# A change to a kernel

A Trainium2 kernel in raw Bass. Each change is traced through the code before it is run; then its result is given, and at the end why.

## The kernel

This version passes the check below. Parts that the changes do not touch are left out, as marked.

~~~python
from contextlib import ExitStack
import concourse.bass as bass
from concourse import mybir
from concourse.alu_op_type import AluOpType as ALU
F32, BF16, I32 = mybir.dt.float32, mybir.dt.bfloat16, mybir.dt.int32
ACT = mybir.ActivationFunctionType
P = 128
N, E, D = 50000, 25000, 128
R, M, H = 50, 64, 4
C = M // H
EPS = 1e-5
G = 8
NB = -(-N // (P * G))
# ... lines 14 to 23 left out
W = T * P
EROW = 256
ER = EPAD // EROW
# ... lines 27 to 31 left out
    def slot(self, m):
        return self.c % m
# ... lines 34 to 49 left out
def after(eng, sem, b, lag=0, per=1, n=None):
    value = per * (b.n + 1 - lag)
    if isinstance(value, int):
        if value <= 0:
            return
        value = value if n is None else min(value, per * n)
    eng.wait_ge(sem, value)
def landed(eng, sems, b, per):
    eng.wait_ge(sems[b.slot(len(sems))], per * (b.turn(len(sems)) + 1))
def freed(eng, sems, b, per):
    value = per * b.turn(len(sems))
    if not (isinstance(value, int) and value == 0):
        eng.wait_ge(sems[b.slot(len(sems))], value)
# ... lines 63 to 65 left out
class Steps:
    def __init__(self, eng, sem, per):
        self.eng, self.sem, self.per = eng, sem, per
    def start(self, batch):
        self.batch, self.k = batch, 0
    def made(self, instruction):
        instruction.then_inc(self.sem, 1)
        self.k += 1
        self.eng.wait_ge(self.sem, self.batch * self.per + self.k)
    def end(self):
        assert self.k == self.per, (self.k, self.per)
def pass_semaphores(nc, ctx, prefix):
    made = []
    def sem(name):
        made.append(nc.alloc_semaphore(prefix + name))
        return made[-1]
# ... lines 82 to 86 left out
def carry(eng, sem):
    eng.sem_inc(sem, 1)
def over_tiles(row, tiles=G):
    return row.unsqueeze(1).broadcast_to([P, tiles, row.shape[-1]])
def over_width(cols, width=D):
    return cols.unsqueeze(2).broadcast_to([P, cols.shape[-1], width])
# ... lines 93 to 98 left out
        last = dve.bn_stats(stats[:, t, :], z[:, t, :])
# ... lines 100 to 104 left out
def prepare(nc, k, a):
    with ExitStack() as ctx:
        sb = lambda name, shape, dt=F32: ctx.enter_context(nc.sbuf_tensor(name, shape, dt))
        ps = lambda name, shape: ctx.enter_context(nc.psum_tensor(name, shape, F32))
        sem = pass_semaphores(nc, ctx, "")
# ... lines 110 to 116 left out
        part = sb("part", [ER, EROW], I32)
# ... lines 118 to 137 left out
        bank = [ps(f"turn_{i}", [P, 512]) for i in range(2)]
        mm = [ps(f"product_{i}", [P, 512]) for i in range(5)]
        block = ctx.enter_context(nc.Block())
        @block.sync
        def _(sp):
# ... lines 143 to 149 left out
            sp.dma_start(rows[:, 3, :], a["edge_weight"].rearrange("(r c) -> r c", c=EROW)).then_inc(idx_loaded, 16)
            sp.wait_ge(zero_made, 1)
            for s in range(0, NB, 7):
                sp.dma_start(k["agg"][s * P * G:(s + 7) * P * G, :].rearrange("(b p k) d -> p b (k d)", p=P, k=G),
                             k["zero"][:].unsqueeze(1).broadcast_to([P, 7, G * D])).then_inc(k["agg_zeroed"], 16)
            sp.wait_ge(rows_made, 1)
            sp.dma_start(k["keep_dram"].rearrange("(r c) -> r c", c=EROW), keep_r[:]).then_inc(keep_stored, 16)
            sp.wait_ge(keep_stored, 16)
            sp.dma_start(k["keep"][:], k["keep_dram"].partition_broadcast(P)).then_inc(keep_loaded, 16)
            sp.wait_ge(keep_loaded, 16)
            for s in range(0, NB, 7):
# ... lines 161 to 167 stand in the diff
        columns = [(k["b_pre_c"], a["L0_gnn_b_pre"]), (k["b1_c"], a["L0_gnn_b1"]), (k["gamma1_c"], a["L1_gnn_gamma"]),
                   (k["beta1_c"], a["L1_gnn_beta"]), (bskip_c, a["L2_gnn_b_skip"])]
        wide = [(k["b2_r"], a["L0_gnn_b2"]), (k["gamma0_r"], a["L0_gnn_gamma"]), (k["beta0_r"], a["L0_gnn_beta"]), (k["b_pre_r"], a["L0_gnn_b_pre"]),
                (k["b_l1_r"], a["L1_gnn_b"]), (k["b1_l3_r"], a["L3_gnn_b1"]), (k["b2_l3_r"], a["L3_gnn_b2"])]
        n_weights = len(weights) + len(columns) + 1 + 2
        @block.scalar
        def _(act):
            with nc.allow_non_contiguous_dma(reason="vectors of a few hundred bytes, once"):
                for tile, source in weights:
                    act.dma_start(tile if isinstance(tile, bass.AP) else tile[:], source).then_inc(w_loaded, 16)
                for tile, source in columns:
                    act.dma_start(tile[:], source.unsqueeze(1)).then_inc(w_loaded, 16)
# ... lines 180 to 183 left out
                for tile, source in wide:
                    act.dma_start(tile[:], source.partition_broadcast(P)).then_inc(wide_loaded, 16)
# ... lines 186 to 188 left out
        def _(pool):
            pool.memset(k["zero"][:], 0.0).then_inc(zero_made, 1)
            pool.memset(k["ident"][:], 0.0).then_inc(pool_steps, 1)
            pool.wait_ge(pool_steps, 1)
            pool.affine_select(out=k["ident"][:], in_=k["ident"][:], compare_op=ALU.not_equal, fill=1.0, base=0,
# ... lines 194 to 213 left out
        def bias_parts(dve, steps, out, row):
            w = row.shape[-1]
            steps.made(dve.tensor_copy(bias_hi[:, 0:w], row))
            steps.made(dve.tensor_tensor(bias_a[:, 0:w], row, bias_hi[:, 0:w], ALU.subtract))
            steps.made(dve.tensor_copy(bias_mid[:, 0:w], bias_a[:, 0:w]))
            steps.made(dve.tensor_tensor(bias_a[:, 0:w], bias_a[:, 0:w], bias_mid[:, 0:w], ALU.subtract))
            steps.made(dve.tensor_scalar(bias_b[:, 0:w], bias_hi[:, 0:w], k["ident"][:, 0:1], None, ALU.mult))
            steps.made(dve.scalar_tensor_tensor(bias_b[:, 0:w], bias_mid[:, 0:w], k["ident"][:, 1:2], bias_b[:, 0:w], ALU.mult, ALU.add))
            steps.made(dve.scalar_tensor_tensor(out, over_tiles(bias_a[:, 0:w], 4), k["ident"][:, 2:3], over_tiles(bias_b[:, 0:w], 4),
                                                ALU.mult, ALU.add))
        tables = [k["src_lo"], k["src_hi"], k["src_c"], k["weight_c"], k["dst_lo"], k["dst_hi"], k["last_c"]]
        @block.vector
        def _(dve):
# ... lines 227 to 245 left out
            dve.scalar_tensor_tensor(rows[:, 6, :], rows[:, 6, :], FAR, dst_f[:, 1:EROW + 1], ALU.mult, ALU.add).then_inc(rows_made, 1)
# ... lines 247 to 278 left out
            dve.tensor_copy(k["w_r"][:], mm[3][:, 0:M + 1])
            dve.tensor_copy(k["b_r"][:], mm[4][:, 0:M + 1])
# ... lines 281 to 288 left out
        def _(pe):
# ... lines 290 to 302 left out
            pe.transpose(mm[2][0:M, 0:M], wskip[:], k["ident"][0:M, 0:M]).then_inc(mul_done, 1)
# ... lines 304 to 313 left out
            pe.matmul(mm[4][:, 256:256 + D], lhs[:, 0, :], k["w2"][:], start=True, stop=True).then_inc(mul_done, 1)
def scatter_rows(pool, table, rows, indices, landed):
    for t in range(T):
        pool.indirect_dma_start(table, bass.IndirectOffsetOnAxis(indices[:, t:t + 1], 0), rows[:, t, :], None,
                                bounds_check=NPAD - 1, oob_is_err=False).then_inc(landed, 16)
def gather_rows(pool, rows, table, indices, landed):
    for t in range(T):
        pool.indirect_dma_start(rows[:, t, :], None, table,
                                bass.IndirectOffsetOnAxis(indices[:, t:t + 1], 0)).then_inc(landed, 16)
def edges_layer0(nc, k, a):
    with ExitStack() as ctx:
        sb = lambda name, shape, dt=F32: ctx.enter_context(nc.sbuf_tensor(name, shape, dt))
        ps = lambda name, shape: ctx.enter_context(nc.psum_tensor(name, shape, F32))
        sem = pass_semaphores(nc, ctx, "")
        index_ready, sindex_ready, turned, xt_ready, h_done, h_ready = map(sem, ("e0_index", "e0_sindex", "e0_turned", "e0_xt", "e0_h_done", "e0_h"))
        summed, r_done, r_ready, out_done, out_ready = map(sem, ("e0_summed", "e0_r_done", "e0_r", "e0_out_done", "e0_out"))
        hot_ready, hot_used, out_steps, degree_steps, counted, const = map(sem, ("e0_hot", "e0_hot_used", "e0_out_steps", "e0_degree_steps", "e0_counted", "e0_const"))
# ... lines 331 to 333 left out
        issued = sem("issued")
        gi, si = sb("gi", [P, 2, T], I32), sb("si", [P, 2, T], I32)
        rows = sb("rows0", [P, 2, T, D])
        xt, hs, agg, r1, out = (sb(x, [P, 2, W]) for x in ("xt", "hs", "aggs", "r1", "e0_rows_out"))
# ... lines 338 to 341 left out
        p_t, p_h, p_r, p_o = (ps(x, [P, W]) for x in ("p_t", "p_h", "p_r", "p_o"))
        p_count = [ps("p_count_src", [P, 512]), ps("p_count_dst", [P, 512])]
        block = ctx.enter_context(nc.Block())
        DEPTH = 4
# ... lines 346 to 366 left out
        def _(pe):
# ... lines 368 to 370 left out
            def step(at):
                if b := at(3):
# ... lines 373 to 375 left out
                    pe.matmul(p_r[:], k["w1"][:], agg[:, s, :], start=True, stop=True).then_inc(r_done, 1)
# ... lines 377 to 390 left out
                if b := at(2):
# ... lines 392 to 394 left out
                    pe.matmul(p_h[:], k["w_pre"][:], xt[:, s, :], start=True, stop=True).then_inc(h_done, 1)
# ... lines 396 to 408 left out
        def _(act):
            def step(at):
                if b := at(2):
# ... lines 412 to 414 left out
                    act.activation(xt[:, s, :], p_t[:], ACT.Copy).then_inc(xt_ready, 1)
                if b := at(3):
# ... lines 417 to 419 left out
                    act.activation(r1[:, s, :], p_r[:], ACT.Relu, bias=k["b1_c"][:]).then_inc(r_ready, 1)
                if b := at(2):
# ... lines 422 to 424 left out
                    act.activation(hs[:, s, :], p_h[:], ACT.Identity, bias=k["b_pre_c"][:]).then_inc(h_ready, 1)
# ... lines 426 to 430 left out
        def _(dve):
            out_steps_ = Steps(dve, out_steps, 1)
            dve.wait_ge(const, 1)
            def step(at):
# ... lines 435 to 442 left out
                if b := at(2):
# ... lines 444 to 447 left out
                    dve.tensor_tensor_scan(agg[:, s, :], k["keep"][:, bass.ds(b.n * W, W)], hs[:, s, :],
                                           agg[:, 1 - s, W - 1:W], ALU.mult, ALU.add).then_inc(summed, 1)
                if b := at(3):
# ... lines 451 to 456 left out
                    dve.scalar_tensor_tensor(tiles(out[:, s, :]), tiles(out[:, s, :]), 0.0, over_tiles(k["none0_r"][:], T),
                                             ALU.max, ALU.subtract).then_inc(out_ready, 1)
# ... lines 459 to 469 left out
            dve.tensor_scalar(deg[:, 1, :], p_count[1][:, 0:COLS], 1.0, None, ALU.add).then_inc(deg_ready, 1)
# ... lines 471 to 474 left out
            dve.tensor_tensor(k["sum_w"][:], k["dinv_src"][:], k["valid"][:], ALU.mult).then_inc(degree_steps, 1)
            dve.wait_ge(degree_steps, 3)
            dve.tensor_tensor(k["square_w"][:], k["sum_w"][:], k["sum_w"][:], ALU.mult)
def edges_sum(nc, k, name, source, weighted):
    with ExitStack() as ctx:
        sb = lambda n, shape, dt=F32: ctx.enter_context(nc.sbuf_tensor(name + n, shape, dt))
        ps = lambda n, shape: ctx.enter_context(nc.psum_tensor(name + n, shape, F32))
        sem = pass_semaphores(nc, ctx, name)
# ... lines 483 to 486 left out
        issued = sem("issued")
        gi, si = sb("gi", [P, 2, T], I32), sb("si", [P, 2, T], I32)
        rows = sb("rows", [P, 2, T, D])
        agg, out = sb("sums", [P, 2, W]), sb("out", [P, 2, W])
        p_t, p_o = [ps(f"p_t{i}", [P, W]) for i in range(2)], [ps(f"p_o{i}", [P, W]) for i in range(2)]
        block = ctx.enter_context(nc.Block())
        DEPTH = 4
# ... lines 494 to 565 left out
def edges_attention(nc, k, a):
    with ExitStack() as ctx:
        sb = lambda n, shape, dt=F32: ctx.enter_context(nc.sbuf_tensor("at_" + n, shape, dt))
        ps = lambda n, shape: ctx.enter_context(nc.psum_tensor("at_" + n, shape, F32))
        sem = pass_semaphores(nc, ctx, "at_")
# ... lines 571 to 575 left out
        U = 4
# ... lines 577 to 579 left out
        issued = sem("issued")
        pe_issued = sem("pe_issued")
# ... lines 582 to 596 left out
        DEPTH = 6
# ... lines 598 to 696 left out
        def _(dve):
            dve.wait_ge(const, 4)
            highest, outs = Steps(dve, max_steps, 4), Steps(dve, out_steps, 1)
            def step(at):
# ... lines 701 to 730 left out
                if b := at(4):
# ... lines 732 to 736 left out
                    dve.tensor_tensor_scan(den[:, s, :], change[:, s, 0, :], change[:, s, 1, :],
                                           den[:, 1 - s, W - 1:W], ALU.mult, ALU.add).then_inc(den_summed, 1)
                    after(dve, weighted, b)
                    after(dve, summed, b, lag=1)
                    dve.tensor_tensor_scan(acc[:, s, :], p_d[0:M, :], v_w[:, s, :],
                                           acc[:, 1 - s, W - 1:W], ALU.mult, ALU.add).then_inc(summed, 1)
                if b := at(2):
# ... lines 744 to 747 left out
                    dve.scalar_tensor_tensor(product[:, s, :], p_q[:], k["b_q"][:], vk[:, b.slot(U), :], ALU.add, ALU.mult).then_inc(product_ready, 1)
            pipeline(dve, EB, U, DEPTH, step)
class NodeInput:
    def __init__(self, sem, n_tables, slots, reads_x=False):
        self.sems = [sem(f"loaded{i}") for i in range(slots)]
        self.per, self.reads_x = 16 * n_tables, reads_x
    def landed(self, eng, b):
        s, turn = b.slot(len(self.sems)), b.turn(len(self.sems))
        more = 16 if self.reads_x and b.is_last(NB) else 0
        eng.wait_ge(self.sems[s], self.per * (turn + 1) + more)
    def load(self, sp, tile, table, b, width=D):
        sem = self.sems[b.slot(len(self.sems))]
# ... lines 760 to 765 left out
def nodes_layer0(nc, k, a):
    with ExitStack() as ctx:
        sb = lambda n, shape, dt=F32: ctx.enter_context(nc.sbuf_tensor("n0_" + n, shape, dt))
        ps = lambda n, shape: ctx.enter_context(nc.psum_tensor("n0_" + n, shape, F32))
        sem = pass_semaphores(nc, ctx, "n0_")
        x_turned, xt_ready, h_done, var1, root1, scale1, norm1, beta_done, gamma_done, res_ready = map(
            sem, ("x_turned", "xt_ready", "h_done", "var1", "root1", "scale1", "norm1", "beta_done", "gamma_done", "res_ready"))
        var2, root2, scale2, x1_ready, x1_turned, x1t_ready, y_done, hs_ready, steps1, steps2, norm_steps1, norm_steps2 = map(
            sem, ("var2", "root2", "scale2", "x1_ready", "x1_turned", "x1t_ready", "y_done", "hs_ready", "steps1", "steps2", "norm_steps1", "norm_steps2"))
        U = 4
        source = NodeInput(sem, 2, U, reads_x=True)
        x1_stored, hs_stored = ([sem(f"{n}{i}") for i in range(2)] for n in ("x1_stored", "hs_stored"))
        x, agg, z = (sb(n, [P, U, G, D]) for n in ("x", "agg", "z"))
        xt, x1, x1t, hs = (sb(n, [P, 2, G, D]) for n in ("xt", "x1", "x1t", "hs"))
# ... lines 780 to 783 left out
        p_x, p_h, p_x1, p_y = (ps(n, [P, G, D]) for n in ("p_x", "p_h", "p_x1", "p_y"))
        block = ctx.enter_context(nc.Block())
        DEPTH = 6
# ... lines 787 to 805 left out
        def _(pool):
            def step(at):
                if b := at(2):
                    u = b.slot(U)
                    after(pool, x_turned, b)
                    pool.tensor_tensor(x[:, u], x[:, u], over_tiles(k["beta0_r"][:]), ALU.add).then_inc(beta_done, 1)
                    after(pool, norm1, b)
                    pool.tensor_tensor(z[:, u], z[:, u], over_tiles(k["gamma0_r"][:]), ALU.mult).then_inc(gamma_done, 1)
                    after(pool, beta_done, b)
                    after(pool, gamma_done, b)
                    pool.tensor_tensor(z[:, u], z[:, u], x[:, u], ALU.add).then_inc(res_ready, 1)
            pipeline(pool, NB, U, DEPTH, step)
        @block.tensor
        def _(pe):
            def step(at):
                if b := at(6):
                    after(pe, x1t_ready, b)
                    after(pe, hs_ready, b, lag=1)
                    for t in range(G):
                        last = pe.matmul(p_y[:, t, :], x1t[:, b.slot(2), t, :], k["w_l1"][:], start=t % 4 == 0, stop=False,
                                         skip_group_check=True)
                    for c in range(2):
                        last = pe.matmul(p_y[:, 4 * c:4 * c + 4, :], k["ones_b"][:], k["bias_l1"][:], start=False, stop=True,
                                         skip_group_check=True)
# ... lines 830 to 836 left out
                if b := at(0):
# ... lines 838 to 841 left out
                    last.then_inc(x_turned, 1)
                if b := at(1):
                    after(pe, xt_ready, b)
                    after(pe, norm1, b, lag=1)
                    for t in range(G):
                        pe.matmul(p_h[:, t, :], xt[:, b.slot(2), t, :], k["w_pre"][:], start=t % 4 == 0, stop=False,
                                  skip_group_check=True)
                    for c in range(2):
                        pe.matmul(p_h[:, 4 * c:4 * c + 4, :], k["ident"][:], agg[:, b.slot(U), 4 * c:4 * c + 4, :], start=False, stop=False,
                                  skip_group_check=True)
                        last = pe.matmul(p_h[:, 4 * c:4 * c + 4, :], k["ones_b"][:], k["bias_h"][:], start=False, stop=True,
                                         skip_group_check=True)
# ... lines 854 to 856 left out
        def _(act):
            def step(at):
# ... lines 859 to 865 left out
                if b := at(5):
                    after(act, x1_turned, b)
                    after(act, y_done, b, lag=2)
                    act.activation(x1t[:, b.slot(2)], p_x1[:], ACT.Copy).then_inc(x1t_ready, 1)
                if b := at(0):
                    after(act, x_turned, b)
                    after(act, h_done, b, lag=2)
                    act.activation(xt[:, b.slot(2)], p_x[:], ACT.Copy).then_inc(xt_ready, 1)
# ... lines 874 to 881 left out
                if b := at(3):
                    s = b.slot(2)
                    after(act, var2, b)
                    act.activation(r2[:, s], mv2[:, s, :, 1], ACT.Sqrt, bias=k["eps"][:]).then_inc(root2, 1)
                if b := at(1):
                    s = b.slot(2)
                    after(act, var1, b)
                    act.activation(r1[:, s], mv1[:, s, :, 1], ACT.Sqrt, bias=k["eps"][:]).then_inc(root1, 1)
            pipeline(act, NB, U, DEPTH, step)
        @block.vector
        def _(dve):
            first, second = Steps(dve, steps1, 3), Steps(dve, steps2, 3)
            norm_first, norm_second = Steps(dve, norm_steps1, 1), Steps(dve, norm_steps2, 1)
            def step(at):
                if b := at(2):
# ... lines 897 to 900 left out
                    dve.scalar_tensor_tensor(nm1[:, s], mv1[:, s, :, 0], -0.5, r1[:, s], ALU.mult, ALU.mult).then_inc(scale1, 1)
                if b := at(4):
# ... lines 903 to 906 left out
                    dve.scalar_tensor_tensor(nm2[:, s], mv2[:, s, :, 0], -0.5, r2[:, s], ALU.mult, ALU.mult).then_inc(scale2, 1)
                if b := at(6):
                    after(dve, y_done, b)
                    freed(dve, hs_stored, b, 16)
                    dve.tensor_tensor(hs[:, b.slot(2)], p_y[:], over_width(k["dinv_src"][:, bass.ds(b.n * G, G)]), ALU.mult).then_inc(hs_ready, 1)
# ... lines 912 to 922 left out
def nodes_batch_stats(nc, k, a):
    with ExitStack() as ctx:
        sb = lambda n, shape, dt=F32: ctx.enter_context(nc.sbuf_tensor("bs_" + n, shape, dt))
        ps = lambda n, shape: ctx.enter_context(nc.psum_tensor("bs_" + n, shape, F32))
        sem = pass_semaphores(nc, ctx, "bs_")
        sum_ready, square_ready, used, const, totals, steps_, root, rows_ready, rows_done = map(
            sem, ("sum", "square", "used", "const", "totals", "steps", "root", "rows_ready", "rows_done"))
        U = 4
        source = NodeInput(sem, 2, U)
        h, agg, sq = sb("h", [P, U, G, D]), sb("agg", [P, U, G, D]), sb("sq", [P, 2, G, D])
        zero = sb("zero", [P, P])
        mean, ex2, var, inv, scale, shift = (sb(n, [P, 1]) for n in ("mean", "ex2", "var", "inv", "scale", "shift"))
# ... lines 935 to 937 left out
        DEPTH = 1
# ... lines 939 to 973 left out
        def _(act):
# ... lines 975 to 981 left out
            act.activation(inv[:], var[:], ACT.Sqrt, bias=k["eps"][:]).then_inc(root, 1)
        @block.vector
        def _(dve):
            def step(at):
                if b := at(0):
                    u = b.slot(U)
                    source.landed(dve, b)
                    dve.tensor_tensor(h[:, u], h[:, u], agg[:, u], ALU.add).then_inc(sum_ready, 1)
# ... lines 990 to 997 left out
            dve.wait_ge(root, 1)
# ... lines 999 to 1008 left out
def nodes_layer1(nc, k, a):
    with ExitStack() as ctx:
        sb = lambda n, shape, dt=F32: ctx.enter_context(nc.sbuf_tensor("n1_" + n, shape, dt))
        sem = pass_semaphores(nc, ctx, "n1_")
        sum_ready, scaled, shifted, z_ready, var, root, scale_ready, x2_ready, steps_ = map(
            sem, ("sum", "scaled", "shifted", "z", "var", "root", "scale", "x2", "steps"))
        U = 4
        source = NodeInput(sem, 3, U)
# ... lines 1017 to 1019 left out
        diff = sb("diff", [P, G])
        stats, mv, r, nm = sb("stats", [P, G, 6]), sb("mv", [P, 2, G, 2]), sb("r", [P, 2, G]), sb("nm", [P, 2, G])
        block = ctx.enter_context(nc.Block())
        DEPTH = 2
# ... lines 1024 to 1038 left out
        def _(pool):
            def step(at):
                if b := at(1):
                    u = b.slot(U)
                    after(pool, scaled, b)
                    pool.tensor_tensor(h[:, u], h[:, u], over_tiles(k["bn_shift_r"][:]), ALU.add).then_inc(shifted, 1)
                if b := at(0):
                    u = b.slot(U)
                    source.landed(pool, b)
                    pool.tensor_tensor(h[:, u], h[:, u], agg[:, u], ALU.add).then_inc(sum_ready, 1)
            pipeline(pool, NB, U, DEPTH, step)
        @block.scalar
        def _(act):
            def step(at):
                if b := at(2):
                    s = b.slot(2)
                    after(act, var, b)
                    act.activation(r[:, s], mv[:, s, :, 1], ACT.Sqrt, bias=k["eps"][:]).then_inc(root, 1)
                    after(act, scale_ready, b)
                    freed(act, x2_stored, b, 16)
                    for t in range(G):
                        last = act.activation(x2[:, s, t, :], h[:, b.slot(U), t, :], ACT.Identity, scale=r[:, s, t:t + 1], bias=nm[:, s, t:t + 1])
# ... lines 1061 to 1063 left out
        def _(dve):
            steps = Steps(dve, steps_, 4)
            def step(at):
                if b := at(2):
# ... lines 1068 to 1070 left out
                    dve.scalar_tensor_tensor(h[:, u], h[:, u], 0.0, x[:, u], ALU.max, ALU.add).then_inc(z_ready, 1)
                    after(dve, z_ready, b)
                    node_stats(dve, steps, h[:, u], stats, mv[:, s], diff[:]).then_inc(var, 1)
                if b := at(1):
                    u = b.slot(U)
                    after(dve, sum_ready, b)
                    for t in range(G):
                        last = dve.scalar_tensor_tensor(h[:, u, t, :], h[:, u, t, :], k["dinv_src"][:, bass.ds(b.n * G + t, 1)], k["bn_scale_r"][:],
                                                        ALU.mult, ALU.mult)
                    last.then_inc(scaled, 1)
                if b := at(2):
                    s = b.slot(2)
                    after(dve, root, b)
                    steps.made(dve.reciprocal(r[:, s], r[:, s]))
                    dve.scalar_tensor_tensor(nm[:, s], mv[:, s, :, 0], -0.5, r[:, s], ALU.mult, ALU.mult).then_inc(scale_ready, 1)
                    steps.end()
            pipeline(dve, NB, U, DEPTH, step)
def nodes_layer2(nc, k, a):
    with ExitStack() as ctx:
# ... lines 1090 to 1117 stand in the diff
                if b := at(0):
                    u = b.slot(U)
# ... lines 1120 to 1129 stand in the diff
            all_landed(sp, x3_stored, NB, 16)
            all_landed(sp, hs_stored, NB, 16)
        @block.gpsimd
        def _(pool):
# ... lines 1134 to 1151 stand in the diff
                    after(pool, gate_in, b, lag=2)
                    pool.tensor_tensor(prod[:, s], msg[:, u], over_tiles(k["w_out"][:]), ALU.mult).then_inc(gated, 1)
            pipeline(pool, NB, U, DEPTH, step)
# ... lines 1155 to 1272 stand in the diff
        sb = lambda n, shape, dt=F32: ctx.enter_context(nc.sbuf_tensor("n3_" + n, shape, dt))
        ps = lambda n, shape: ctx.enter_context(nc.psum_tensor("n3_" + n, shape, F32))
        sem = pass_semaphores(nc, ctx, "n3_")
        sum_ready, scaled, g_ready, turned, gt_ready, y_done, y_ready = map(sem, ("sum", "scaled", "g", "turned", "gt", "y_done", "y"))
        U = 4
        source = NodeInput(sem, 2, U)
        stored = [sem(f"stored{i}") for i in range(2)]
        h, agg = sb("h", [P, U, G, D]), sb("agg", [P, U, G, D])
        gt, y = sb("gt", [P, 2, G, D]), sb("y", [P, 2, G, D])
        p_t, p_y = [ps(f"p_t{i}", [P, G, D]) for i in range(2)], [ps(f"p_y{i}", [P, G, D]) for i in range(2)]
        block = ctx.enter_context(nc.Block())
        DEPTH = 3
        @block.sync
        def _(sp):
            def step(at):
                if b := at(0):
                    u = b.slot(U)
                    after(sp, turned, b, lag=U)
                    source.load(sp, h[:, u], k["hs3"], b)
                    source.load(sp, agg[:, u], k["agg"], b)
# ... lines 1293 to 1298 left out
        def _(pool):
            def step(at):
                if b := at(0):
                    u = b.slot(U)
                    source.landed(pool, b)
                    pool.tensor_tensor(h[:, u], h[:, u], agg[:, u], ALU.add).then_inc(sum_ready, 1)
            pipeline(pool, NB, U, DEPTH, step)
        @block.tensor
        def _(pe):
            def step(at):
                if b := at(3):
# ... lines 1310 to 1312 left out
                    for t in range(G):
                        last = pe.matmul(p_y[s][:, t, :], gt[:, s, t, :], k["w2_l3"][:], start=True, stop=True)
                    last.then_inc(y_done, 1)
                if b := at(2):
# ... lines 1317 to 1319 left out
                    for t in range(G):
                        last = pe.transpose(p_t[s][:, t, :], h[:, b.slot(U), t, :], k["ident"][:])
# ... lines 1322 to 1324 left out
        def _(act):
            def step(at):
                if b := at(3):
# ... lines 1328 to 1330 left out
                    act.activation(y[:, s], p_y[s][:], ACT.Copy).then_inc(y_ready, 1)
                if b := at(2):
# ... lines 1333 to 1335 left out
                    act.activation(gt[:, s], p_t[s][:], ACT.Copy).then_inc(gt_ready, 1)
            pipeline(act, NB, U, DEPTH, step)
        @block.vector
        def _(dve):
            def step(at):
                if b := at(1):
# ... lines 1342 to 1348 left out
                    dve.scalar_tensor_tensor(h[:, u], h[:, u], 0.0, over_width(k["dinv_dst"][:, bass.ds(b.n * G, G)]), ALU.max, ALU.mult).then_inc(g_ready, 1)
            pipeline(dve, NB, U, DEPTH, step)
def nodes_layer3_out(nc, k, a):
    with ExitStack() as ctx:
        sb = lambda n, shape, dt=F32: ctx.enter_context(nc.sbuf_tensor("n4_" + n, shape, dt))
        sem = pass_semaphores(nc, ctx, "n4_")
        sum_ready, scaled, z_ready, var, root, scale_ready, out_ready, steps_ = map(
            sem, ("sum", "scaled", "z", "var", "root", "scale", "out", "steps"))
        U = 4
        source = NodeInput(sem, 3, U)
# ... lines 1359 to 1361 left out
        diff = sb("diff", [P, G])
        stats, mv, r, nm = sb("stats", [P, G, 6]), sb("mv", [P, 2, G, 2]), sb("r", [P, 2, G]), sb("nm", [P, 2, G])
        block = ctx.enter_context(nc.Block())
        DEPTH = 2
# ... lines 1366 to 1387 left out
        def _(pool):
            def step(at):
                if b := at(0):
                    u = b.slot(U)
                    source.landed(pool, b)
                    pool.tensor_tensor(h[:, u], h[:, u], agg[:, u], ALU.add).then_inc(sum_ready, 1)
            pipeline(pool, NB, U, DEPTH, step)
        @block.scalar
        def _(act):
            def step(at):
                if b := at(2):
                    s = b.slot(2)
                    after(act, var, b)
                    act.activation(r[:, s], mv[:, s, :, 1], ACT.Sqrt, bias=k["eps"][:]).then_inc(root, 1)
                    after(act, scale_ready, b)
                    freed(act, stored, b, 16)
                    for t in range(G):
                        last = act.activation(out[:, s, t, :], h[:, b.slot(U), t, :], ACT.Identity, scale=r[:, s, t:t + 1], bias=nm[:, s, t:t + 1])
# ... lines 1406 to 1408 left out
        def _(dve):
            steps = Steps(dve, steps_, 5)
            def step(at):
                if b := at(2):
# ... lines 1413 to 1415 left out
                    steps.made(dve.tensor_tensor(h[:, u], h[:, u], x[:, u], ALU.add))
                    node_stats(dve, steps, h[:, u], stats, mv[:, s], diff[:]).then_inc(var, 1)
                if b := at(1):
                    u = b.slot(U)
                    after(dve, sum_ready, b)
                    for t in range(G):
                        last = dve.scalar_tensor_tensor(h[:, u, t, :], h[:, u, t, :], k["dinv_dst"][:, bass.ds(b.n * G + t, 1)], k["b2_l3_r"][:],
                                                        ALU.mult, ALU.add)
                    last.then_inc(scaled, 1)
                if b := at(2):
                    s = b.slot(2)
                    after(dve, root, b)
                    steps.made(dve.reciprocal(r[:, s], r[:, s]))
                    dve.scalar_tensor_tensor(nm[:, s], mv[:, s, :, 0], -0.5, r[:, s], ALU.mult, ALU.mult).then_inc(scale_ready, 1)
                    steps.end()
            pipeline(dve, NB, U, DEPTH, step)
def build(nc, a, passes=99):
    with ExitStack() as ctx:
        made = {}
        for name, shape, dt in (
                ("ident", [P, P], F32), ("zero", [P, G * D], F32), ("eps", [P, 1], F32), ("keep", [P, EPAD], BF16), ("count_iota", [P, COLS], F32),
                ("valid", [P, COLS], F32), ("dinv_src", [P, COLS], F32), ("dinv_dst", [P, COLS], F32),
                ("sum_w", [P, COLS], F32), ("square_w", [P, COLS], F32),
                ("src_lo", [P, ET], F32), ("src_hi", [P, ET], F32), ("src_c", [P, ET], F32), ("weight_c", [P, ET], F32),
# ... lines 1440 to 1446 stand in the diff
                ("b_pre_c", [P, 1], F32), ("b1_c", [P, 1], F32), ("gamma1_c", [P, 1], F32), ("beta1_c", [P, 1], F32),
                ("b2_r", [P, D], F32), ("none0_r", [P, D], F32), ("gamma0_r", [P, D], F32), ("beta0_r", [P, D], F32),
                ("b_pre_r", [P, D], F32), ("b_l1_r", [P, D], F32), ("b1_l3_r", [P, D], F32), ("b2_l3_r", [P, D], F32),
                ("ones_b", [P, P], BF16), ("bias_h", [P, 4, D], BF16), ("bias_l1", [P, 4, D], BF16), ("bias_r", [P, 4, M + 1], BF16),
                ("bn_scale_r", [P, D], F32), ("bn_shift_r", [P, D], F32)):
            made[name] = ctx.enter_context(nc.sbuf_tensor("k_" + name, shape, dt))
        for name, width in (("agg", D), ("agg_m", M), ("x1", D), ("hs1", D), ("x2", D), ("x3", D), ("hs3", D), ("hs4", D)):
            made[name] = nc.dram_tensor("t_" + name, [NPAD, width], F32).ap()
        k = made
        k["keep_dram"] = nc.dram_tensor("t_keep", [EPAD], BF16).ap()
# ... lines 1457 to 1501 left out
~~~

## The check

Each version is built for the chip and then run in the instruction-level simulator with its race detector on. The run must end, and the outputs must be finite and agree with the reference within bounds. A version can fail by a data race, a semaphore race, a deadlock, NaN or inf, wrong values, a read of memory that it has not written, or a refusal by the build. The simulator fills memory that was never written with NaN and refuses most reads of bytes that still belong to an earlier tile.

## Change 1, to the kernel above

~~~diff
--- before.py
+++ after.py
@@ -161,7 +161,7 @@
                 sp.dma_start(k["agg_m"][s * P * G:(s + 7) * P * G, :].rearrange("(b p k) d -> p b (k d)", p=P, k=G),
                              k["zero"][:, 0:G * M].unsqueeze(1).broadcast_to([P, 7, G * M])).then_inc(k["agg_m_zeroed"], 16)
         weights = [(k["w_pre"], a["L0_gnn_W_pre"]), (k["w1"], a["L0_gnn_W1"]), (k["w2"], a["L0_gnn_W2"]), (k["w_l1"], a["L1_gnn_W"]),
-                   (k["w_m2n"], a["L2_gnn_W_m2n"]), (k["w1_l3"], a["L3_gnn_W1"]), (k["w2_l3"], a["L3_gnn_W2"]),
+                   (k["w_m2n"][0:M, :], a["L2_gnn_W_m2n"]), (k["w_m2n"][M:2 * M, :], a["L2_gnn_W_m2n"]), (k["w1_l3"], a["L3_gnn_W1"]), (k["w2_l3"], a["L3_gnn_W2"]),
                    (wn2m, a["L2_gnn_W_n2m"]), (wedge, a["L2_gnn_W_edge"]), (we, a["L2_gnn_W_e"]), (wskip, a["L2_gnn_W_skip"]),
                    (wqkv[:, 0, :], a["L2_gnn_W_q"]), (wqkv[:, 1, :], a["L2_gnn_W_v"]), (wqkv[:, 2, :], a["L2_gnn_W_k"]),
                    (wbeta, a["L2_gnn_W_beta"].rearrange("(j m) o -> m (j o)", m=M))]
@@ -1090,28 +1090,28 @@
         sb = lambda n, shape, dt=F32: ctx.enter_context(nc.sbuf_tensor("n2_" + n, shape, dt))
         ps = lambda n, shape: ctx.enter_context(nc.psum_tensor("n2_" + n, shape, F32))
         sem = pass_semaphores(nc, ctx, "n2_")
-        x_turned, xt_ready, r_done, xr_ready, gated, gate_in, beta_ready, diff_ready, mix_ready = map(
-            sem, ("x_turned", "xt_ready", "r_done", "xr", "gated", "gate_in", "beta", "diff", "mix"))
+        x_turned, xt_ready, r_done, gated, gate_in, beta_ready, diff_ready, mix_ready = map(
+            sem, ("x_turned", "xt_ready", "r_done", "gated", "gate_in", "beta", "diff", "mix"))
         mix_turned, mixt_ready, m_done, z_ready, var, root, scale_ready, x3_ready = map(
             sem, ("mix_turned", "mixt", "m_done", "z", "var", "root", "scale", "x3"))
         x3_turned, x3t_ready, y_done, hs_ready, gate_steps, mix_steps, steps_, pool_steps = map(
             sem, ("x3_turned", "x3t", "y_done", "hs", "gate_steps", "mix_steps", "steps", "pool_steps"))
-        U = 4
+        U = 6
         source = NodeInput(sem, 2, U)
         x3_stored, hs_stored = ([sem(f"{n}{i}") for i in range(2)] for n in ("x3_stored", "hs_stored"))
         x, msg = sb("x", [P, U, G, D]), sb("msg", [P, U, G, M])
         xt, z, x3, x3t, hs = (sb(n, [P, 2, G, D]) for n in ("xt", "z", "x3", "x3t", "hs"))
         prod, mix = sb("prod", [P, 2, G, M]), sb("mix", [P, 2, G, M])
-        xr = sb("xr", [P, 2, G, M + 1])
-        mixt = sb("mixt", [M, 2, G, P])
+        mixt = sb("mixt", [P, 2, G // 2, P])
         gate = sb("gate", [P, 2, G])
         diff = sb("diff", [P, G])
         stats, mv, r, nm = sb("stats", [P, G, 6]), sb("mv", [P, 2, G, 2]), sb("r", [P, 2, G]), sb("nm", [P, 2, G])
         half = sb("half", [P, G])
-        issued, pe_issued = sem("issued"), sem("pe_issued")
-        p_x, p_r, p_mix, p_y = (ps(n, [P, G, D]) for n in ("p_x", "p_r", "p_mix", "p_y"))
+        issued = sem("issued")
+        p_x, p_r, p_y = (ps(n, [P, G, D]) for n in ("p_x", "p_r", "p_y"))
+        p_mix = ps("p_mix", [P, G // 2, P])
         block = ctx.enter_context(nc.Block())
-        DEPTH = 4
+        DEPTH = 6
         @block.sync
         def _(sp):
             def step(at):
@@ -1120,10 +1120,10 @@
                     after(sp, z_ready, b, lag=U)
                     source.load(sp, x[:, u], k["x2"], b)
                     source.load(sp, msg[:, u], k["agg_m"], b, M)
-                if b := at(4):
+                if b := at(6):
                     after(sp, hs_ready, b)
                     sp.dma_start(table_rows(k["hs3"], b.n), flat(hs[:, b.slot(2)])).then_inc(hs_stored[b.slot(2)], 16)
-                if b := at(2):
+                if b := at(4):
                     after(sp, x3_ready, b)
                     sp.dma_start(table_rows(k["x3"], b.n), flat(x3[:, b.slot(2)])).then_inc(x3_stored[b.slot(2)], 16)
             pipeline(sp, NB, U, DEPTH, step)
@@ -1134,18 +1134,17 @@
             pool.memset(half[:], -0.5).then_inc(pool_steps, 1)
             pool.wait_ge(pool_steps, 1)
             def step(at):
-                if b := at(1):
-                    s, u = b.slot(2), b.slot(U)
-                    after(pool, xr_ready, b)
-                    after(pool, mix_turned, b, lag=2)
-                    pool.tensor_tensor(mix[:, s], xr[:, s, :, 0:M], msg[:, u], ALU.subtract).then_inc(diff_ready, 1)
-                if b := at(2):
+                if b := at(4):
                     s = b.slot(2)
                     after(pool, var, b)
                     carry(pool, issued)
                     pool.tensor_scalar(r[:, s], mv[:, s, :, 1], EPS, None, ALU.add).then_inc(pool_steps, 1)
                     pool.wait_ge(pool_steps, b.n + 2)
                     pool.tensor_tensor(r[:, s], r[:, s], half[:], ALU.pow).then_inc(root, 1)
+                if b := at(2):
+                    s, u = b.slot(2), b.slot(U)
+                    after(pool, diff_ready, b)
+                    pool.tensor_tensor(mix[:, s], mix[:, s], msg[:, u], ALU.add).then_inc(mix_ready, 1)
                 if b := at(0):
                     s, u = b.slot(2), b.slot(U)
                     source.landed(pool, b)
@@ -1155,118 +1154,122 @@
         @block.tensor
         def _(pe):
             def step(at):
-                if b := at(4):
+                if b := at(6):
                     after(pe, x3t_ready, b)
-                    after(pe, z_ready, b, lag=-1, n=NB)
+                    after(pe, z_ready, b, lag=-2, n=NB)
                     after(pe, hs_ready, b, lag=1)
                     for t in range(G):
                         last = pe.matmul(p_y[:, t, :], x3t[:, b.slot(2), t, :], k["w1_l3"][:], start=True, stop=True)
                     last.then_inc(y_done, 1)
+                if b := at(0):
+                    source.landed(pe, b)
+                    after(pe, x3t_ready, b, lag=6)
+                    after(pe, xt_ready, b, lag=1)
+                    for t in range(G):
+                        last = pe.transpose(p_x[:, t, :], x[:, b.slot(U), t, :], k["ident"][:])
+                    last.then_inc(x_turned, 1)
+                if b := at(3):
+                    s = b.slot(2)
+                    after(pe, mix_ready, b)
+                    after(pe, mixt_ready, b, lag=1)
+                    for t in range(G // 2):
+                        last = pe.transpose(p_mix[:, t, :], mix[:, s, 2 * t:2 * t + 2, :].rearrange("p k d -> p (k d)"), k["ident"][:])
+                    last.then_inc(mix_turned, 1)
                 if b := at(1):
                     after(pe, xt_ready, b)
-                    after(pe, xr_ready, b, lag=1)
-                    for t in range(G):
-                        last = pe.matmul(p_r[:, t, 0:M + 1], xt[:, b.slot(2), t, :], k["w_r"][:], start=True, stop=True)
+                    after(pe, diff_ready, b, lag=1)
+                    after(pe, gate_in, b, lag=1)
+                    for t in range(G):
+                        pe.matmul(p_r[:, t, 0:M + 1], xt[:, b.slot(2), t, :], k["w_r"][:], start=t % 4 == 0, stop=False,
+                                  skip_group_check=True)
+                    for c in range(2):
+                        last = pe.matmul(p_r[:, 4 * c:4 * c + 4, 0:M + 1], k["ones_b"][:], k["bias_r"][:], start=False, stop=True,
+                                         skip_group_check=True)
                     last.then_inc(r_done, 1)
                 if b := at(3):
+                    after(pe, mixt_ready, b)
+                    after(pe, hs_ready, b, lag=3)
+                    after(pe, z_ready, b, lag=1)
+                    for t in range(G):
+                        part = slice(M * (t % 2), M * (t % 2 + 1))
+                        last = pe.matmul(p_y[:, 4 * (t % 2) + t // 2, :], mixt[part, b.slot(2), t // 2, :], k["w_m2n"][part, :], start=True, stop=True)
+                    last.then_inc(m_done, 1)
+                if b := at(5):
                     after(pe, x3_ready, b)
-                    after(pe, xt_ready, b, lag=-2, n=NB)
+                    after(pe, xt_ready, b, lag=-5, n=NB)
                     after(pe, x3t_ready, b, lag=1)
                     for t in range(G):
                         last = pe.transpose(p_x[:, t, :], x3[:, b.slot(2), t, :], k["ident"][:])
                     last.then_inc(x3_turned, 1)
-                if b := at(2):
-                    s = b.slot(2)
-                    after(pe, mix_ready, b)
-                    after(pe, mixt_ready, b, lag=1)
-                    carry(pe, pe_issued)
-                    for t in range(G):
-                        last = pe.transpose(p_mix[0:M, t, :], mix[:, s, t, :], k["ident"][:])
-                    last.then_inc(mix_turned, 1)
-                if b := at(0):
-                    source.landed(pe, b)
-                    after(pe, x3t_ready, b, lag=3)
-                    after(pe, xt_ready, b, lag=1)
-                    for t in range(G):
-                        last = pe.transpose(p_x[:, t, :], x[:, b.slot(U), t, :], k["ident"][:])
-                    last.then_inc(x_turned, 1)
-                if b := at(2):
-                    after(pe, mixt_ready, b)
-                    after(pe, hs_ready, b, lag=2)
-                    after(pe, z_ready, b, lag=1)
-                    for t in range(G):
-                        last = pe.matmul(p_y[:, t, :], mixt[:, b.slot(2), t, :], k["w_m2n"][:], start=True, stop=True)
-                    last.then_inc(m_done, 1)
             pipeline(pe, NB, U, DEPTH, step)
         @block.scalar
         def _(act):
             def step(at):
-                if b := at(3):
+                if b := at(2):
+                    s = b.slot(2)
+                    after(act, gate_in, b)
+                    act.activation(gate[:, s], gate[:, s], ACT.Sigmoid).then_inc(beta_ready, 1)
+                if b := at(0):
+                    after(act, x_turned, b)
+                    after(act, r_done, b, lag=2)
+                    act.activation(xt[:, b.slot(2)], p_x[:], ACT.Copy).then_inc(xt_ready, 1)
+                if b := at(3):
+                    after(act, mix_turned, b)
+                    after(act, m_done, b, lag=2)
+                    act.activation(mixt[:, b.slot(2)], p_mix[:], ACT.Copy).then_inc(mixt_ready, 1)
+                if b := at(4):
+                    s = b.slot(2)
+                    after(act, scale_ready, b)
+                    freed(act, x3_stored, b, 16)
+                    after(act, x3_turned, b, lag=2)
+                    for t in range(G):
+                        last = act.activation(x3[:, s, t, :], z[:, s, t, :], ACT.Identity, scale=r[:, s, t:t + 1], bias=nm[:, s, t:t + 1])
+                    last.then_inc(x3_ready, 1)
+                if b := at(5):
                     after(act, x3_turned, b)
                     after(act, y_done, b, lag=2)
                     act.activation(x3t[:, b.slot(2)], p_x[:], ACT.Copy).then_inc(x3t_ready, 1)
-                if b := at(2):
-                    after(act, mix_turned, b)
-                    after(act, m_done, b, lag=2)
-                    act.activation(mixt[:, b.slot(2)], p_mix[0:M], ACT.Copy).then_inc(mixt_ready, 1)
-                if b := at(0):
-                    after(act, x_turned, b)
-                    after(act, r_done, b, lag=2)
-                    act.activation(xt[:, b.slot(2)], p_x[:], ACT.Copy).then_inc(xt_ready, 1)
-                if b := at(1):
-                    s = b.slot(2)
-                    after(act, gate_in, b)
-                    act.activation(gate[:, s], gate[:, s], ACT.Sigmoid).then_inc(beta_ready, 1)
-                if b := at(2):
-                    s = b.slot(2)
-                    after(act, scale_ready, b)
-                    freed(act, x3_stored, b, 16)
-                    after(act, x3_turned, b, lag=2)
-                    for t in range(G):
-                        last = act.activation(x3[:, s, t, :], z[:, s, t, :], ACT.Identity, scale=r[:, s, t:t + 1], bias=nm[:, s, t:t + 1])
-                    last.then_inc(x3_ready, 1)
             pipeline(act, NB, U, DEPTH, step)
         @block.vector
         def _(dve):
             gates, mixes, steps = Steps(dve, gate_steps, 1), Steps(dve, mix_steps, 1), Steps(dve, steps_, 3)
             def step(at):
-                if b := at(4):
+                if b := at(2):
+                    s, u = b.slot(2), b.slot(U)
+                    mixes.start(b.n)
+                    after(dve, r_done, b)
+                    after(dve, mix_turned, b, lag=2)
+                    mixes.made(dve.tensor_tensor(mix[:, s], p_r[:, :, 0:M], msg[:, u], ALU.subtract))
+                    after(dve, beta_ready, b)
+                    dve.tensor_tensor(mix[:, s], mix[:, s], over_width(gate[:, s], M), ALU.mult).then_inc(diff_ready, 1)
+                    mixes.end()
+                if b := at(6):
                     after(dve, y_done, b)
                     freed(dve, hs_stored, b, 16)
                     dve.tensor_tensor(hs[:, b.slot(2)], p_y[:], over_width(k["dinv_dst"][:, bass.ds(b.n * G, G)]), ALU.mult).then_inc(hs_ready, 1)
+                if b := at(4):
+                    s = b.slot(2)
+                    after(dve, root, b)
+                    dve.scalar_tensor_tensor(nm[:, s], mv[:, s, :, 0], -0.5, r[:, s], ALU.mult, ALU.mult).then_inc(scale_ready, 1)
                 if b := at(1):
                     s = b.slot(2)
                     gates.start(b.n)
                     after(dve, gated, b)
-                    after(dve, mix_ready, b, lag=2)
+                    after(dve, diff_ready, b, lag=2)
                     gates.made(dve.tensor_reduce(gate[:, s], prod[:, s], mybir.AxisListType.X, ALU.add))
                     gates.end()
                     after(dve, r_done, b)
-                    after(dve, diff_ready, b, lag=2)
-                    dve.tensor_tensor(xr[:, s], p_r[:, :, 0:M + 1], over_tiles(k["b_r"][:]), ALU.add).then_inc(xr_ready, 1)
-                    after(dve, xr_ready, b)
-                    dve.tensor_tensor(gate[:, s], gate[:, s], xr[:, s, :, M], ALU.add).then_inc(gate_in, 1)
-                if b := at(2):
+                    dve.tensor_tensor(gate[:, s], gate[:, s], p_r[:, :, M], ALU.add).then_inc(gate_in, 1)
+                if b := at(3):
                     s, u = b.slot(2), b.slot(U)
                     after(dve, m_done, b)
                     after(dve, x3_ready, b, lag=2)
-                    dve.tensor_tensor(z[:, s], p_y[:], x[:, u], ALU.add).then_inc(z_ready, 1)
+                    dve.tensor_tensor(z[:, s].rearrange("p (q h) d -> p q h d", h=2), p_y[:].rearrange("p (h q) d -> p q h d", h=2),
+                                      x[:, u].rearrange("p (q h) d -> p q h d", h=2), ALU.add).then_inc(z_ready, 1)
                     after(dve, z_ready, b)
                     steps.start(b.n)
                     node_stats(dve, steps, z[:, s], stats, mv[:, s], diff[:]).then_inc(var, 1)
                     steps.end()
-                if b := at(1):
-                    s, u = b.slot(2), b.slot(U)
-                    mixes.start(b.n)
-                    after(dve, diff_ready, b)
-                    after(dve, beta_ready, b)
-                    mixes.made(dve.tensor_tensor(mix[:, s], mix[:, s], over_width(gate[:, s], M), ALU.mult))
-                    mixes.end()
-                    dve.tensor_tensor(mix[:, s], mix[:, s], msg[:, u], ALU.add).then_inc(mix_ready, 1)
-                if b := at(2):
-                    s = b.slot(2)
-                    after(dve, root, b)
-                    dve.scalar_tensor_tensor(nm[:, s], mv[:, s, :, 0], -0.5, r[:, s], ALU.mult, ALU.mult).then_inc(scale_ready, 1)
             pipeline(dve, NB, U, DEPTH, step)
 def nodes_layer3_middle(nc, k, a):
     with ExitStack() as ctx:
@@ -1440,7 +1443,7 @@
                 ("dst_lo", [P, ET], F32), ("dst_hi", [P, ET], F32), ("last_c", [P, ET], F32), ("dst_c", [P, ET], F32),
                 ("gather_i", [P, ET], I32), ("scatter_i", [P, ET], I32), ("dst_i", [P, ET], I32),
                 ("w_pre", [P, D], F32), ("w1", [P, D], F32), ("w2", [P, D], F32), ("w_l1", [P, D], F32),
-                ("w_m2n", [M, D], F32), ("w1_l3", [P, D], F32), ("w2_l3", [P, D], F32),
+                ("w_m2n", [P, D], F32), ("w1_l3", [P, D], F32), ("w2_l3", [P, D], F32),
                 ("w_q", [P, 2 * M], F32), ("w_vk", [P, 2 * M], F32), ("w_ev", [R + 1, 2 * M], F32), ("w_r", [P, M + 1], F32),
                 ("b_q", [P, 1], F32), ("b_r", [P, M + 1], F32), ("w_out", [P, M], F32),
                 ("head_sum", [P, H], F32), ("head_spread", [H, M], F32),
~~~

### Trace

1. Hunks in order.
   - `weights`: `w_m2n` becomes two DMAs, rows 0:64 and 64:128.
   - `nodes_layer2` set-up: `xr`, `xr_ready` and `pe_issued` go; U 4→6; DEPTH 4→6; `mixt` becomes [128,2,4,128]; `p_mix` becomes [128,4,128].
   - SP: the hs3 store moves to at(6), the x3 store to at(4).
   - Pool: the subtraction goes, the final `mix` add arrives at at(2), root moves to at(4).
   - PE: new order y(6), x(0), mix turn(3), r(1) with a bias matmul, m(3) on half rows, x3(5).
   - ACT and DVE are reordered to the same stages.
   - `build`: `w_m2n` becomes [P, D].

2. Weights. `k["w_m2n"][0:M, :]` is an AP, like `wqkv[:, 0, :]`, and the loop uses an AP as it is. Source [64,128] matches both halves, and `n_weights` uses `len(weights)`, so the total rises by one DMA. Waits on that total and any other reader of `w_m2n` are in unprinted lines.

3. Space. PSUM: `p_x`, `p_r`, `p_y` take 4096 B, two banks each; `p_mix` takes 4·128·4 = 2048 B, one bank. Seven of eight. SBUF: x +8192, msg +4096, xr −4160, mixt −4096 is +4032 B net. The layer's own buffers come to about 90 KiB; the full total cannot be formed because EPAD, on which the width of `keep` rests, is not printed. Growth is small.

4. Slots. NB = ceil(50000/1024) = 49. U=6 is divisible by 2 and by 6, so `slot(2)`, `slot(U)` and the turns stay consistent. Load of batch 6 into slot 0 waits `after(sp, z_ready, b, lag=U)`, value 1, that is z(0). z(0) reads `x`, and follows m_done(0), mix_turned(0), mix_ready(0), hence both msg readers; prod(0) precedes it through `gated`. Slots are free, and all waits on the slot's load semaphore precede its next increment. The `pipeline` body is left out.

5. `p_x`, shared by x(i) and x3(i-5). x3 waits `xt_ready, lag=-5`: value (i-5)+1+5 = i+1, so xt(i) has read it. The next x(i+1) waits `x3t_ready, lag=6`: value i-4, so x3t(i-5) has read it. First trip: b=0 of x3 at i=5 needs xt count 6. Tail: b=48 at i=53 would ask 54, clamped by n=NB to 49; there x3t lag=1 guards x3 against x3.

6. `p_y`, shared by y(i-6) and m(i-3). y waits `z_ready, lag=-2`: value i-3, z up to i-4, the last m written. m waits `hs_ready, lag=3`: (i-3)+1-3 = i-5, hs up to i-6. At i=20: y(14) needs z count 17, m(17) needs hs count 15. Both settle on the exact previous occupant.

7. Do the two row tiles of m collide in a bank? Even t uses partitions 0:64 and writes index t//2, 0..3, bank 0; odd t uses 64:128 and writes 4..7, bank 1. The Trainium skill's PSUM page forbids different row tiles in one bank at once; here each bank sees one row tile. Both operands slice the same `part`, starting at 0 or 64. Each matmul has start and stop on its own columns, so a cleared bit cannot hurt a finished group.

8. Layout of the packed turn. Transposing tiles 2t, 2t+1 puts tile 2t+k, channel d at partition 64k+d. m reads `mixt[part, ., t//2, :]` with part from t%2: tile t. z reads `p (h q) d -> p q h d`: index 4h+q is tile 2q+h, matching z and x as (q h). That is three free dims, within the three-dimensional tensor-tensor layout since partitions are counted separately. Only `p_y` is in PSUM.

9. `p_r` bias. t=0 and t=4 start and clear banks 0 and 1; other t land on cleared bits and overwrite; the bias matmul of 4·65 = 260 columns then adds. Bits and flags agree with the PSUM accumulation rules. `bias_r` is [P,4,M+1] and already declared in the passing kernel; is it filled? Its writer is not printed. `bias_parts` writes hi, mid and remainder in rows 0, 1, 2, its output has four tiles, and `b_r` has the matching M+1 width, but the call itself falls in left-out lines.

10. `p_r` reuse. r(i-1) waits diff_ready and gate_in with lag=1, so both DVE readers of r(i-2) are done: the subtraction precedes diff_ready by `mixes.made`, the column M read is gate_in itself.

11. `mix` and `gate`. DVE subtraction of b waits `mix_turned, lag=2`; the multiply waits beta_ready; Pool's add waits diff_ready; the PE turn waits mix_ready. The gate reduction waits `diff_ready, lag=2`, behind the multiply that read gate(b-2). prod(b) waits `gate_in, lag=2`, behind the reduction of b-2.

12. Later buffers. z(b) waits `x3_ready, lag=2`, which also implies scale and root of b-2, so `mv` is free. r(b) on Pool follows var(b), which follows x3(b-2). nm likewise. `stats` and `diff`: before statistics of i-3, DVE has waited root(i-4), which follows var(i-4). xt, mixt, x3t, x3 and hs keep their lag-2 or stored waits. The dropped `carry(pe, pe_issued)` had no printed waiter.

13. Deadlock at steady i. PE y(i-6): x3t(i-6), z(i-4), hs(i-7), all round i-1. x(i): loads and round i-1. Turn(i-3): mix_ready(i-3), Pool round i-1. r(i-1): diff(i-2), which needs beta(i-2) from ACT's first block, needing gate_in(i-2) of round i-1. m(i-3): mixt(i-3), where ACT has passed xt(i) already, and hs(i-6), where DVE needs y_done already issued. x3(i-5): x3_ready of round i-1.

14. Remaining engines. Pool's root(i-4) needs var(i-4), round i-1; then diff(i-2). DVE's scale(i-4) needs that root; its at(1) needs r_done(i-1), free after diff(i-2), which it made earlier. ACT x3(i-4) needs scale(i-4), then x3t(i-5) needs PE's last block. No cycle; early trips skip non-positive waits.

15. Semaphores. diff_ready is now incremented only by DVE and mix_ready only by Pool. `pool_steps` is 1+(b+1) = b+2 as waited. `mixes` and `gates` make one step each, `steps` keeps three.

16. Weighing. No printed line yields a fault. The riskiest new access is the half-row m matmuls into `p_y`, closed by `4 * (t % 2) + t // 2` and `after(pe, hs_ready, b, lag=3)`. What remains open is the unprinted fill of `bias_r`, other uses of `w_m2n`, and `pipeline` at U=6. The forecast is a pass.

Verdict before the run: it passes the check (chance of passing: 82 in 100).

### Result

The version passed the check.

## Why change 1 passed

A near version failed with a data race:

~~~text
PsumBankConflict: PSUM bank conflict (core 0): PE WRITE(n2_p_y) and the earlier PE WRITE(n2_p_y) both use PSUM bank 4, partitions 0-31, and nothing orders them: the earlier instruction is PE instruction #5103 and engine PE is only synchronized with PE instructions through #5092. PSUM collision: two Tensor Engine matmuls from different row tiles (stationary operands at SBUF partitions 0 and 64, tiling mode 64x128) write the same PSUM bank quadrant (partitions 0-127 and 0-127) without ordering. The PE array runs different row tiles of one tiling mode concurrently; on trn2 this is NRT error 1004 (PSUM_COLLISION) at 4 or more fp32 columns per matmul and silently wrong sums at 1-2 columns.
[cut]
~~~

From that version to this one:

~~~diff
--- before.py
+++ after.py
@@ -1193,5 +1193,5 @@
                     for t in range(G):
                         part = slice(M * (t % 2), M * (t % 2 + 1))
-                        last = pe.matmul(p_y[:, t, :], mixt[part, b.slot(2), t // 2, :], k["w_m2n"][part, :], start=True, stop=True)
+                        last = pe.matmul(p_y[:, 4 * (t % 2) + t // 2, :], mixt[part, b.slot(2), t // 2, :], k["w_m2n"][part, :], start=True, stop=True)
                     last.then_inc(m_done, 1)
                 if b := at(5):
@@ -1265,5 +1265,6 @@
                     after(dve, m_done, b)
                     after(dve, x3_ready, b, lag=2)
-                    dve.tensor_tensor(z[:, s], p_y[:], x[:, u], ALU.add).then_inc(z_ready, 1)
+                    dve.tensor_tensor(z[:, s].rearrange("p (q h) d -> p q h d", h=2), p_y[:].rearrange("p (h q) d -> p q h d", h=2),
+                                      x[:, u].rearrange("p (q h) d -> p q h d", h=2), ALU.add).then_inc(z_ready, 1)
                     after(dve, z_ready, b)
                     steps.start(b.n)
~~~

The easiest place to break was the half-row product into `p_y`. `part = slice(M * (t % 2), M * (t % 2 + 1))` puts even `t` on partitions 0 to 63 and odd `t` on 64 to 127, so these are two row tiles of the PE array.

The near version wrote `p_y[:, t, :]`. A tile is 128 × 4 = 512 B, so indices 0 to 3 fill one 2 KiB bank, and consecutive matmuls of both row tiles landed in it with nothing ordering them. The message reports this: stationary operands at partitions 0 and 64, both writing `n2_p_y` in bank 4. The two are likely from one `t` loop.

The rule is in the message and in the Trainium skill's PSUM page: different row tiles may not use one bank at the same time, and software must keep them apart.

The index `4 * (t % 2) + t // 2` sends even `t` to indices 0 to 3 and odd `t` to 4 to 7, one row tile per bank. The second hunk keeps the values right: `p (h q) d -> p q h d` reads index 4h+q as tile 2q+h, matching `z` and `x`. `hs_ready` with `lag=3` and `z_ready` with `lag=1` order this product behind earlier readers of `p_y`.

The trace in hindsight. The forecast was right. Step 7 decided it, naming the row-tile collision and the index that avoids it; step 8 checked the permuted read. 

Recounted: seven PSUM banks, +4032 B net, `p_x` counts i+1 and i-4, `p_y` counts 17 and 15 at i=20, and 260 bias columns.

Step 2 (other uses of `w_m2n`), step 3 (the full SBUF total), step 4 (the body of `pipeline`) and step 9 (the fill of `bias_r`) rested on left-out lines. The pass settles these for the check. A run on a chip is not run.

To carry over. When a matmul is split into halves of the partition range, list which bank each row tile writes and give each its own. If that permutes the output tiles, check that the reader undoes the same permutation.
